# A change to a kernel

A Trainium2 kernel in raw Bass. Each change is traced through the code before it is run; then its result is given, and at the end why.

## The inputs

From the reference program:

~~~python
kernel_name = 'mk_vit_tower_d1_tok_img4096_r4_6351e1'
~~~

The reference program's inputs, by name, type and shape:

~~~text
x: float32 [32, 128, 64, 2]
L0_tok_log_dt: float32 [128]
L0_tok_B: float32 [128, 64, 2]
L0_tok_inv_A_real: float32 [128, 64]
L0_tok_A_imag: float32 [128, 64]
L0_attn_weight: float32 [1024, 1024]
L0_attn_bias: float32 [1024]
L0_ffn_W: float32 [1024, 1024]
L0_ffn_b: float32 [1024]
L0_ffn_A: float32 [4, 8, 1024]
L0_ffn_Bm: float32 [4, 1024, 8]
L0_ffn_Wr: float32 [4, 1024]
~~~

## The kernel

This version passes the check below. Parts that the changes do not touch are left out, as marked.

~~~python
from contextlib import ExitStack
from math import factorial, log, pi
import concourse.bass as bass
from concourse import mybir
F32 = mybir.dt.float32
F32R = mybir.dt.float32r
F16 = mybir.dt.float16
BF16 = mybir.dt.bfloat16
U32 = mybir.dt.uint32
ALU = mybir.AluOpType
ACT = mybir.ActivationFunctionType
AX = mybir.AxisListType
P = 128
C, H, N = 32, 128, 64
L = 1024
E, R = 4, 8
ER = E * R
G = ER + E
KB = L // P
HT = 8
TT = HT * C
TILES = H // HT
SUB = TT // P
HS = P // C
KL = 3 * ER + 2
HALF = L // 2
XSCALE = 256.0
WSCALE = 2.0 ** 14
LORA_SCALE = 2.0
EPS = 1e-5
MAGIC = 1.5 * 2.0 ** 23
TWO_PI_HI = 6.28125
TWO_PI_LO = 2 * pi - TWO_PI_HI
TURN_HI = 0.15915493667125702
TURN_LO = 1 / (2 * pi) - TURN_HI
LN2 = log(2)
LN2_HI = 0.693359375
LN2_LO = LN2 - LN2_HI
EXPS = 14
NOT_SIGN = 0x7FFFFFFF
EXPONENT = 0x7F800000
ROOT = 2.0 ** 64
SPLITS = (0, 1, 2, 3, 4, 5, 8, 6, 9, 7, 10, 11, 12, 13, 14, 15)
BELOW_PI = 3.1415925
BELOW_TWO_PI = 6.283185
NA = KB + 2
PRE = EXPS + 40
def at_least(engine, semaphore, value):
    if isinstance(value, int) and value <= 0:
        return
    engine.wait_ge(semaphore, value)
def program(nc, x, log_dt, B, inv_A_real, A_imag, attn_w, attn_b, ffn_w, ffn_b, lora_a, lora_b,
            gate_w, out):
    with ExitStack() as ctx:
        def sb(name, shape, dt=F32):
            return ctx.enter_context(nc.sbuf_tensor(name, shape, dt))
        def sem(name):
            return ctx.enter_context(nc.semaphore(name))
# ... lines 59 to 96 left out
        result = sb("result", [P, SUB, L])
        junk = sb("junk", [P, L], BF16)
        stat_1 = sb("stat_1", [P, 8])
        stat_2 = sb("stat_2", [P, 8])
# ... lines 101 to 112 left out
        def by_token(buffer, part):
            return buffer.bitcast(F16).rearrange("p (s l) -> p s l", s=2)[:, part, :]
        def x1_part(part, first=False):
            return (x2[:, 1, :] if first else x1[:, :]).bitcast(F16).rearrange("p (s k t) -> p s k t", s=2, k=KB)[:, part, :, :]
        def x2_part(i, part):
            return x2[:, i, :].bitcast(F16).rearrange("p (s k t) -> p s k t", s=2, k=KB)[:, part, :, :]
        ps_g1 = ctx.enter_context(nc.psum_tensor("ps_g1", [P, 2, HALF], F32))
        ps_g2 = ctx.enter_context(nc.psum_tensor("ps_g2", [P, 2, HALF], F32))
        ps_a = ctx.enter_context(nc.psum_tensor("ps_a", [P, 2, HALF], F32))
        ps_x = ctx.enter_context(nc.psum_tensor("ps_x", [P, HALF], F32))
        ps_p = ctx.enter_context(nc.psum_tensor("ps_p", [P, HALF], F32))
        def whole(ps):
            return ps[:, :, :].rearrange("p a b -> p (a b)")
        s_const = sem("constants_ready")
        s_small = sem("small_inputs_loaded")
# ... lines 128 to 135 left out
        s_wload = [sem(f"weight_block_loaded_{n}") for n in range(2 * KB)]
        s_wg = sem("lora_a_loaded")
        s_wgn = sem("lora_a_loaded_for_norm")
        s_norm = sem("weight_squares_summed")
        s_rows = sem("weight_row_squares_summed")
        s_diag = sem("weight_norms_read")
        s_top = sem("weight_top_over_blocks")
        s_wall = sem("weight_top_over_partitions")
        s_wt = sem("attn_weight_block_transposed")
        s_wf, s_wf_0 = sem("ffn_weight_transposed"), sem("first_ffn_rows_transposed")
        s_power = sem("weight_power_done")
        s_whi = sem("weight_hi_done")
        s_wlo = sem("weight_lo_done")
        s_wg_t = sem("lora_a_transposed")
        s_wg_hi = sem("lora_a_hi_done")
        s_wg_lo = sem("lora_a_lo_done")
        s_lb = sem("lora_b_loaded")
        s_lbn = sem("lora_b_split")
        s_lbt = sem("lora_b_transposed")
# ... lines 155 to 170 left out
        s_ssq1, s_ssq2 = sem("square_sum1_ready"), sem("square_sum2_ready")
        s_log1, s_log2 = sem("log_var1_ready"), sem("log_var2_ready")
        s_y1, s_y2 = sem("rstd_guess1_ready"), sem("rstd_guess2_ready")
# ... lines 174 to 197 left out
        def raw_block(n):
            return attn_slots[n] if n < KB else stage[:, n - KB, :]
        def attn_columns(n, part, ks):
            return (wa_hi, wa_lo)[part][:, ks, n * P:(n + 1) * P]
        def attn_pieces(n):
            ps = (ps_g1, ps_g2, ps_g1, ps_g2, ps_g2, None, ps_g2, None)[n]
            if ps is None:
                return [(ps_x[:, :], slice(0, 4)), (ps_p[:, :], slice(4, KB))]
            return [(whole(ps), slice(0, KB))]
        def ffn_split(n, part):
            if n < KB + 3:
                return by_token((h2_tok[:, 1, :], result[:, 0, :], result[:, 1, :])[n - KB], part)
            return by_token(stage[:, n - KB - 2, :], part)
        def ffn_columns(n, part):
            return (wf_hi, wf_lo)[part][:, :, (n - KB) * P:(n - KB + 1) * P]
        def split_done(n):
            return SPLITS.index(n) + 1
        area = {"y": y[:, :], "x1_tok": x1_tok[:, :], "params": params[:, :], "x1": x1[:, :],
                "m": m[:, :, :, :].rearrange("p a b c -> p (a b c)"),
                "h_tok": h_tok[:, :, :].rearrange("p a b -> p (a b)"),
                "m_im": m_im[:, :, :].rearrange("p a b -> p (a b)")}
        used = dict.fromkeys(area, 0)
        def scratch(where, *shape):
            n = 1
            for k in shape:
                n *= k
            a = area[where][:, used[where]:used[where] + n]
            used[where] += n
            assert used[where] <= area[where].shape[1], where
            if len(shape) == 3:
                return a.rearrange("p (a b c) -> p a b c", b=shape[1], c=shape[2])
            return a if len(shape) == 1 else a.rearrange("p (a b) -> p a b", b=shape[-1])
        exps = scratch("params", 2 + 5 * N)
        ldt, ia = exps[:, 0:1], exps[:, 1:1 + N]
# ... lines 232 to 253 left out
        def after(t, i):
            return (t, 1) if i == 0 else (t + 1, 0)
        def before(t, i):
            return (t - 1, 1) if i == 0 else (t, 0)
        def columns(T, i):
            return bass.ds(T * HT + HS * i, HS)
        block = ctx.enter_context(nc.Block())
        @block.sync
        def _(sp):
            for dst, src in ((ldt, log_dt.rearrange("(h a) -> h a", a=1)), (ia, inv_A_real), (ai, A_imag),
                             (bb, B)):
                sp.dma_start(dst, src).then_inc(s_small, 16)
            def load_x(T):
                at_least(sp, s_xt, T)
                for i in range(SUB):
                    for twice in range(2):
                        sp.dma_start(x_raw[:, i, twice, :], x_rows[columns(T, i), :, :]).then_inc(s_x, 16)
            def turn_weights(first, end):
                for n in range(first, end):
                    for part, ready in enumerate((s_whi, s_wlo)):
                        sp.wait_ge(ready, split_done(n))
                        sp.dma_start_transpose(ffn_columns(n, part), ffn_split(n, part))\
                            .then_inc(s_wf_0 if n == KB else s_wf, 16)
            def turn_x1(t, i):
                first = (t, i) == (0, 1)
                if first:
                    sp.wait_ge(s_wt, 5)
                else:
                    at_least(sp, s_g1, 2 * t + i)
                sp.wait_ge(s_hi1, 2 * t + i + 1)
                sp.dma_start_transpose(x1_part(0, first), by_token(x1_tok[:, :], 0)).then_inc(s_x1, 16)
                sp.wait_ge(s_lo1, 2 * t + i + 1)
                sp.dma_start_transpose(x1_part(1, first), by_token(x1_tok[:, :], 1)).then_inc(s_x1, 16)
            def turn_x2(t, i):
                if (t, i) == (0, 1):
                    sp.wait_ge(s_g1, 2)
                at_least(sp, s_g2, 2 * t + i - 1)
                sp.wait_ge(s_hi2, 2 * t + i + 1)
                sp.dma_start_transpose(x2_part(i, 0), by_token(x2_tok, 0)).then_inc(s_x2, 16)
                sp.wait_ge(s_lo2, 2 * t + i + 1)
                sp.dma_start_transpose(x2_part(i, 1), by_token(x2_tok, 1)).then_inc(s_x2, 16)
            def store(t, i):
                sp.wait_ge(s_result, 2 * t + i + 1)
                for q in range(HS):
                    sp.dma_start(out_rows[HT * t + HS * i + q, :, :], result[q * C:(q + 1) * C, i, :])\
                        .then_inc(s_out[i], 16)
            def load_lora_a(rows, landed):
                sp.dma_start(rows[0:ER, :], lora_a.rearrange("e r i -> (e r) i")).then_inc(landed, 16)
                sp.dma_start(rows[ER:G, :], gate_w).then_inc(landed, 16)
# ... lines 303 to 340 left out
            for o in range(2):
                sp.wait_ge(s_result_last, o + 1)
                for q in range(HS if o == 0 else 2):
                    sp.dma_start(out_rows[HT * t + HS + q, :, o * HALF:(o + 1) * HALF],
                                 result[q * C:(q + 1) * C, 1, o * HALF:(o + 1) * HALF]).then_inc(s_out[1], 16)
            sp.wait_ge(s_out[0], 64 * TILES)
            sp.wait_ge(s_out[1], 64 * (TILES - 1) + 128)
        @block.tensor
        def _(pe):
            def turn_x(T):
                pe.wait_ge(s_x, 64 * T + 64)
                at_least(pe, s_xt_sb, T)
                for part in range(2):
                    for i in range(SUB):
                        rows = x_raw[:, i, :, :].rearrange("p d (n r) -> p r (d n)", r=2)[:, part, :]
                        mm = pe.transpose(ps_x[:, part * TT + i * P:part * TT + (i + 1) * P], rows,
                                          ident[:, :])
                mm.then_inc(s_xt, 1)
            def s4(T, i):
                if isinstance(T, int) and (T, i) == (0, 0):
                    pe.wait_ge(s_u_0, 1)
                else:
                    pe.wait_ge(s_u, T + 1)
                pe.wait_ge(s_m, 2 * T + i + 1)
                at_least(pe, s_xn1, 2 * T + i)
                for a in range(KB):
                    for q in range(HS):
                        mm = pe.matmul(ps_a[q * C:(q + 1) * C, a // 4, (a % 4) * P:(a % 4 + 1) * P],
                                       m[:, i, q, a * C:(a + 1) * C], u[:, HS * i + q, :], start=True, stop=True)
                mm.then_inc(s_s4, 1)
            def attn_part(t, i, ks, halves=(0, 1), ps=ps_g1):
                for k in ks:
                    for part, ws in ((0, wa_hi), (0, wa_lo), (1, wa_hi)):
                        for o in halves:
                            mm = pe.matmul(ps[:, o, :], x1_part(part, ps is ps_g2)[:, k, :], ws[:, k, o * HALF:(o + 1) * HALF],
                                           start=k == 0 and part == 0 and ws is wa_hi,
                                           stop=k == KB - 1 and part == 1)
                return mm
            def attn(t, i):
                pe.wait_ge(s_x1, 32 * (2 * t + i + 1))
                at_least(pe, s_h2, 2 * t + i)
                attn_part(t, i, range(KB)).then_inc(s_g1, 1)
            def add_squares(rows, ps_low, ps_high, first, last):
                for k in range(KB):
                    part = rows[:, k * P:(k + 1) * P]
                    mm = pe.matmul((ps_low, ps_high)[k // 4][:, k % 4 * P:(k % 4 + 1) * P], part, part,
                                   start=first and k % 4 == 0, stop=last and k % 4 == 3)
                return mm
            def square_attn(first, end):
                for n in range(first, end):
                    pe.wait_ge(s_wload[n], 16)
                    mm = add_squares(raw_block(n), ps_g2[:, 0, :], ps_g2[:, 1, :], n == 0, n == KB - 1)
                if end == KB:
                    mm.then_inc(s_norm, 1)
            def square_ffn(first, end):
                for n in range(first, end):
                    pe.wait_ge(s_wload[n], 16)
                    add_squares(raw_block(n), ps_x, ps_p, n == KB, False)
            def square_lora_a():
                pe.wait_ge(s_wgn, 32)
                add_squares(wg_norm_rows, ps_x, ps_p, False, True).then_inc(s_norm, 1)
            def turn_weight(n):
                for ps, ks in attn_pieces(n):
                    for k in range(ks.start, ks.stop):
                        mm = pe.transpose(ps[:, (k - ks.start) * P:(k - ks.start + 1) * P],
                                          raw_block(n)[:, k * P:(k + 1) * P], ident[:, :])
                mm.then_inc(s_wt, 1)
            def project(t, i):
                pe.wait_ge(s_x2, 32 * (2 * t + i + 1))
                at_least(pe, s_lora_sb, 2 * t + i)
                x2_hi, x2_lo = x2_part(i, 0), x2_part(i, 1)
                for k in range(KB):
                    pe.matmul(ps_p[:, 0:2 * G], x2_hi[:, k, :], wg[:, k, :, :].rearrange("p a b -> p (a b)"),
                              start=k == 0, stop=False)
                    mm = pe.matmul(ps_p[:, 0:G], x2_lo[:, k, :], wg_hi[:, k, :], start=False, stop=k == KB - 1)
                mm.then_inc(s_proj, 1)
            def ffn_part(t, i, ks):
                if 0 in ks:
                    at_least(pe, s_result, 2 * t + i)
                x2_hi, x2_lo = x2_part(i, 0), x2_part(i, 1)
                for k in ks:
                    for xs, ws in ((x2_hi, wf_hi), (x2_hi, wf_lo), (x2_lo, wf_hi)):
                        for o in range(2):
                            pe.matmul(ps_g2[:, o, :], xs[:, k, :], ws[:, k, o * HALF:(o + 1) * HALF],
                                      start=k == 0 and xs is x2_hi and ws is wf_hi, stop=False)
            def turn_lora(t, i):
                pe.wait_ge(s_soft, 6 * (2 * t + i) + 6)
                pe.transpose(ps_p[0:KL, P:2 * P], lora_split[:, :].bitcast(F32), ident[:, :])\
                    .then_inc(s_lora_t, 1)
            def ffn_end(t, i):
                pe.wait_ge(s_lora_sb, 2 * t + i + 1)
                for o in range(2):
                    mm = pe.matmul(ps_g2[:, o, :], lora_t[:, :], lb[:, o * HALF:(o + 1) * HALF],
                                   start=False, stop=True)
                mm.then_inc(s_g2, 1)
            def turn_lora_a():
                pe.wait_ge(s_wg, 32)
                for k in range(KB):
                    mm = pe.transpose(ps_p[:, k * G:(k + 1) * G], wg_rows[:, k * P:(k + 1) * P], ident[0:G, 0:G])
                mm.then_inc(s_wg_t, 1)
            def turn_lora_b():
                pe.wait_ge(s_lbn, 3)
                pe.wait_ge(s_h2, 1)
                for o in range(2):
                    for j in range(4):
                        mm = pe.transpose(ps_g1[0:KL, o, j * P:(j + 1) * P], lbn[:, 4 * o + j, :].bitcast(F32),
                                          ident[:, :])
                    mm.then_inc(s_lbt, 1)
# ... lines 449 to 454 left out
            square_attn(2, KB)
            turn_x(0)
            pe.wait_ge(s_pre_act, 6)
            for first, dst, ready in ((0, ps_g1, PRE - 1), (N, ps_a, PRE)):
                pe.wait_ge(s_pre_dve, ready)
                for a in range(KB):
                    mm = pe.transpose(dst[:, a // 4, (a % 4) * P:(a % 4 + 1) * P], qn[:, a, first:first + 2 * N],
# ... lines 462 to 465 left out
            pe.wait_ge(s_xt_sb, 1)
            pe.wait_ge(s_pre_act, 3)
            square_ffn(KB, KB + 2)
            pe.wait_ge(s_diag, 1)
            turn_weight(1)
            pe.wait_ge(s_q, 2)
            s4(0, 0)
            square_ffn(KB + 2, KB + 4)
            square_lora_a()
            pe.wait_ge(s_wlo, split_done(0))
            turn_weight(2)
            pe.wait_ge(s_wlo, split_done(1))
            turn_weight(3)
            pe.wait_ge(s_wlo, split_done(3))
            turn_weight(4)
            pe.wait_ge(s_diag, 2)
            turn_weight(5)
            pe.wait_ge(s_wlo, split_done(4))
            turn_weight(6)
            pe.wait_ge(s_x1, 32)
            attn_part(0, 0, range(0, 4), (0,))
            s4(0, 1)
            pe.wait_ge(s_wlo, split_done(5))
            turn_weight(7)
            attn_part(0, 0, range(4, KB), (0,))
            pe.wait_ge(s_wlo, split_done(7))
            attn_part(0, 0, range(KB), (1,)).then_inc(s_g1, 1)
            turn_x(1)
            turn_lora_a()
            pe.wait_ge(s_x1, 64)
            attn_part(0, 1, range(KB), ps=ps_g2).then_inc(s_g1, 1)
            turn_lora_b()
            pe.wait_ge(s_wg_hi, 1)
            pe.wait_ge(s_wg_lo, 1)
            project(0, 0)
            pe.wait_ge(s_lb_sb, 2)
            pe.wait_ge(s_wf_0, 32)
            pe.wait_ge(s_wf, 32 * (KB - 1))
            pe.wait_ge(s_h2, 2)
            def ffn(t, i):
                ffn_part(t, i, range(0, 6))
                turn_lora(t, i)
                ffn_part(t, i, range(6, KB))
                ffn_end(t, i)
            def step(t, i):
                b = before(t, i)
                s4(*after(t, i))
                attn(t, i)
                project(*b)
                ffn(*b)
            ffn(0, 0)
            s4(1, 0)
            project(0, 1)
            ffn(0, 1)
            turn_x(2)
            s4(1, 1)
            attn(1, 0)
            step(1, 1)
            with pe.Fori(2, TILES - 1) as t:
                turn_x(t + 1)
                step(t, 0)
                step(t, 1)
            t = TILES - 1
            step(t, 0)
            attn(t, 1)
            project(t, 0)
            ffn_part(t, 0, range(0, 6))
            turn_lora(t, 0)
            ffn_part(t, 0, range(6, KB))
            ffn_end(t, 0)
            project(t, 1)
            pe.wait_ge(s_h2, 2 * TILES)
            for o in range(2):
                cols = slice(o * HALF, (o + 1) * HALF)
                for k in range(KB):
                    if (o, k) == (0, 6):
                        turn_lora(t, 1)
                    for part, ws in ((0, wf_hi), (0, wf_lo), (1, wf_hi)):
                        pe.matmul(ps_g1[:, o, :], x2_part(1, part)[:, k, :], ws[:, k, cols],
                                  start=k == 0 and part == 0 and ws is wf_hi, stop=False)
                pe.wait_ge(s_lora_sb, 2 * TILES)
                pe.matmul(ps_g1[:, o, :], lora_t[:, :], lb[:, cols], start=False, stop=True).then_inc(s_g2_last, 1)
        @block.scalar
        def _(act):
            def copy_x(T):
                act.wait_ge(s_xt, T + 1)
                at_least(act, s_terms, 4 * T)
                act.activation(x_t[:, :, :].rearrange("p a b -> p (a b)"), ps_x[:, :], ACT.Copy)\
                    .then_inc(s_xt_sb, 1)
            def phases(T):
                at_least(act, s_frac, T)
                for k in range(HT):
                    a = act.activation(phase[:, k, :], steps_b[:, :], ACT.Identity,
                                       scale=z_turn[:, bass.ds(T * HT + k, 1)], bias=quarter[:, :])
                a.then_inc(s_quarter, 1)
            def first_decays(half):
                for k in range(HS * half, HS * half + HS):
                    a = act.activation(decay[:, k, :], steps_b[:, :], ACT.Exp, scale=z_re[:, k:k + 1])
                a.then_inc((s_decay_0, s_decay)[half], 1)
            def decays(T):
                act.wait_ge(s_u, T)
                for k in range(HT):
                    a = act.activation(decay[:, k, :], steps_b[:, :], ACT.Exp,
                                       scale=z_re[:, bass.ds(T * HT + k, 1)])
                a.then_inc(s_decay, 1)
            def sines(T):
                act.wait_ge(s_frac, T + 1)
                act.activation(turn[:, :, :], turn[:, :, :], ACT.Sin, scale=-BELOW_TWO_PI).then_inc(s_sin, 1)
                act.preload_act_table_set("natural_log_exp_and_others")
            def square_1(T, i):
                act.wait_ge(s_nm1, 2 * T + i + 1)
                act.activation(junk[:, :], whole(ps_a), ACT.Square, bias=stat_1[:, 1:2],
                               accum_out=stat_1[:, 2:3]).then_inc(s_ssq1, 1)
            def square_2(t, i):
                act.wait_ge(s_nm2, 2 * t + i + 1)
                act.activation(junk[:, :], h2_tok[:, i, :], ACT.Square, bias=stat_2[:, 1:2],
                               accum_out=stat_2[:, 2:3]).then_inc(s_ssq2, 1)
            def rstd_guess(T, i, stat, ready, log, done):
                act.wait_ge(ready, 2 * T + i + 1)
                act.activation(stat[:, 3:4], stat[:, 2:3], ACT.Ln, bias=eps[:, :], scale=1 / L).then_inc(log, 1)
                act.wait_ge(log, 2 * T + i + 1)
                act.activation(stat[:, 4:5], stat[:, 3:4], ACT.Exp, scale=-0.5).then_inc(done, 1)
            def high_1(T, i):
                act.wait_ge(s_xn1, 2 * T + i + 1)
                at_least(act, s_x1, 32 * (2 * T + i))
                act.activation(by_token(x1_tok[:, :], 0), y[:, :], ACT.Copy).then_inc(s_hi1, 1)
            def high_2(t, i):
                act.wait_ge(s_xn2, 2 * t + i + 1)
                at_least(act, s_x2, 32 * (2 * t + i))
                act.activation(by_token(x2_tok, 0), xn[:, :], ACT.Copy).then_inc(s_hi2, 1)
            def gate_exp(t, i):
                act.wait_ge(s_soft, 6 * (2 * t + i) + 2)
                act.activation(gates[:, :], proj[:, ER:G], ACT.Exp, scale=unscale[:, 1:2], bias=stat_g[:, 1:2],
                               accum_out=stat_g[:, 2:3]).then_inc(s_gexp, 1)
            def square_rows(*blocks):
                for n in blocks:
                    act.wait_ge(s_wload[n], 16)
                    at_least(act, s_rows, n - KB - KB // 2)
                    act.activation(junk[:, :], raw_block(n), ACT.Square,
                                   accum_out=norms[:, n - KB:n - KB + 1]).then_inc(s_rows, 1)
            def attn_hi(*blocks):
                for n in blocks:
                    act.wait_ge(s_power, 5)
                    act.wait_ge(s_wt, n + 1)
                    for ps, ks in attn_pieces(n):
                        a = act.activation(attn_columns(n, 0, ks), ps.rearrange("p (k o) -> p k o", o=P), ACT.Copy,
                                           scale=scale[:, 0:1])
                    a.then_inc(s_whi, 1)
            def ffn_hi(*blocks):
                for n in blocks:
                    act.wait_ge(s_power, 10)
                    if n < KB + 3:
                        act.wait_ge(s_wt, (2, 6, 7)[n - KB])
                    else:
                        act.wait_ge(s_wlo, split_done(n - 2))
                    act.activation(ffn_split(n, 0), raw_block(n), ACT.Copy, scale=scale[:, 1:2]).then_inc(s_whi, 1)
            act.preload_act_table_set("exp_and_others")
            act.wait_ge(s_fill, 1)
            act.wait_ge(s_small, 64)
            act.wait_ge(s_pre_dve, EXPS + 1)
            act.activation(th, zr[:, 0, :], ACT.Tanh, scale=0.5).then_inc(s_pre_act, 1)
            act.activation(ex, zr[:, 0, :], ACT.Exp).then_inc(s_pre_act, 1)
            act.wait_ge(s_pre_pe, 1)
            act.activation(z_re[:, :], ps_p[:, 0:P], ACT.Copy).then_inc(s_pre_act, 1)
# ... lines 630 to 656 left out
            attn_hi(0, 1)
            square_1(0, 0)
            rstd_guess(0, 0, stat_1, s_ssq1, s_log1, s_y1)
            square_rows(12, 13)
            high_1(0, 0)
            attn_hi(2, 3)
            square_rows(14, 15)
            attn_hi(4, 5)
            ffn_hi(8)
            attn_hi(6)
            ffn_hi(9)
            attn_hi(7)
            act.wait_ge(s_rows, KB // 2)
            square_1(0, 1)
            rstd_guess(0, 1, stat_1, s_ssq1, s_log1, s_y1)
            ffn_hi(10)
            high_1(0, 1)
            ffn_hi(11, 12, 13)
            copy_x(1)
            square_2(0, 0)
            rstd_guess(0, 0, stat_2, s_ssq2, s_log2, s_y2)
            ffn_hi(14)
            act.wait_ge(s_wlo, split_done(8))
            high_2(0, 0)
            ffn_hi(15)
            act.wait_ge(s_wg_t, 1)
            act.activation(wg_hi, ps_p[:, 0:KB * G].rearrange("p (k o) -> p k o", o=G), ACT.Copy,
                           scale=scale[:, 1:2]).then_inc(s_wg_hi, 1)
            phases(1)
            square_2(0, 1)
            rstd_guess(0, 1, stat_2, s_ssq2, s_log2, s_y2)
            for o in range(2):
                act.wait_ge(s_lbt, o + 1)
                act.activation(lb[:, o * HALF:(o + 1) * HALF], ps_g1[0:KL, o, :], ACT.Copy).then_inc(s_lb_sb, 1)
            gate_exp(0, 0)
            high_2(0, 1)
            decays(1)
            sines(1)
            square_1(1, 0)
            rstd_guess(1, 0, stat_1, s_ssq1, s_log1, s_y1)
            gate_exp(0, 1)
            high_1(1, 0)
            phases(2)
            decays(2)
            copy_x(2)
            def step(t, i, waves):
                n = after(t, i)
                square_1(*n)
                rstd_guess(*n, stat_1, s_ssq1, s_log1, s_y1)
                high_1(*n)
                if waves:
                    sines(t + 1)
                square_2(t, i)
                rstd_guess(t, i, stat_2, s_ssq2, s_log2, s_y2)
                gate_exp(*before(t, i))
                high_2(t, i)
            square_1(1, 1)
            rstd_guess(1, 1, stat_1, s_ssq1, s_log1, s_y1)
            high_1(1, 1)
            sines(2)
            square_2(1, 0)
            rstd_guess(1, 0, stat_2, s_ssq2, s_log2, s_y2)
            high_2(1, 0)
            step(1, 1, False)
            with act.Fori(2, TILES - 1) as t:
                phases(t + 1)
                decays(t + 1)
                copy_x(t + 1)
                step(t, 0, True)
                step(t, 1, False)
            t = TILES - 1
            step(t, 0, False)
            square_2(t, 1)
            rstd_guess(t, 1, stat_2, s_ssq2, s_log2, s_y2)
            gate_exp(t, 0)
            high_2(t, 1)
            gate_exp(t, 1)
            act.wait_ge(s_result_last, 2)
            for q in range(2, HS):
# ... lines 736 to 747 left out
            def top_over_partitions(k):
                pool.wait_ge(s_top, k + 1)
                pool.partition_all_reduce(top[:, k, 1:2], top[:, k, 0:1], P, bass.bass_isa.ReduceOp.max)\
                    .then_inc(s_wall, 1)
# ... lines 752 to 754 left out
        def _(dve):
            done = [0]
            def link(op, *args, **kwargs):
                at_least(dve, s_pre_dve, done[0])
                done[0] += 1
                op(*args, **kwargs).then_inc(s_pre_dve, 1)
            def tt(o, a, b, op):
                link(dve.tensor_tensor, o, a, b, op)
# ... lines 763 to 836 left out
            assert done[0] == PRE
            def round_turns(T):
                dve.wait_ge(s_quarter, T + 1)
                dve.tensor_scalar(turn[:, :, :], phase[:, :, :], MAGIC, MAGIC, ALU.add, ALU.subtract)\
                    .then_inc(s_round, 1)
                dve.wait_ge(s_round, T + 1)
                dve.tensor_tensor(turn[:, :, :], turn[:, :, :], phase[:, :, :], ALU.subtract).then_inc(s_frac, 1)
            def make_u(T):
                dve.wait_ge(s_sin, T + 1)
                dve.wait_ge(s_decay, T + 1)
                at_least(dve, s_s4, 2 * T)
                dve.tensor_tensor(u[:, :, :], decay[:, :, :], turn[:, :, :], ALU.mult).then_inc(s_u, 1)
            def make_first_u(half):
                heads = slice(HS * half, HS * half + HS)
                dve.wait_ge(s_sin, 1)
                dve.wait_ge((s_decay_0, s_decay)[half], 1)
                dve.tensor_tensor(u[:, heads, :], decay[:, heads, :], turn[:, heads, :], ALU.mult)\
                    .then_inc((s_u_0, s_u)[half], 1)
            def make_m(T, i):
                J = 2 * T + i
                dve.wait_ge(s_xt_sb, T + 1)
                at_least(dve, s_s4, J - 1)
                if isinstance(T, int):
                    at_least(dve, s_m, J)
                for part, dst in enumerate((m[:, i, :, :], m_im[:, :, :])):
                    c = x_t[:, part, i * P:(i + 1) * P].rearrange("p (h c) -> p h c", h=HS)\
                        .unsqueeze(2).broadcast_to((P, HS, KB, C))
                    f = (q1, q2)[part][:, :, columns(T, i)].rearrange("p a h -> p h a")\
                        .unsqueeze(3).broadcast_to((P, HS, KB, C))
                    if isinstance(T, int) and J == 0:
                        dve.wait_ge(s_q, part + 1)
                    dve.tensor_tensor(dst.rearrange("p h (a c) -> p h a c", a=KB), c, f, ALU.mult)\
                        .then_inc(s_terms, 1)
                dve.wait_ge(s_terms, 2 * J + 2)
                dve.tensor_tensor(m[:, i, :, :], m[:, i, :, :], m_im[:, :, :], ALU.add).then_inc(s_m, 1)
            def keep_h(T, i):
                J = 2 * T + i
                dve.wait_ge(s_s4, J + 1)
                dve.scalar_tensor_tensor(out=h_tok[:, i, :], in0=whole(ps_a), scalar=1.0, in1=bias_bc[:, :],
                                         op0=ALU.mult, op1=ALU.add, accum_out=stat_1[:, 0:1]).then_inc(s_htok, 1)
                dve.wait_ge(s_htok, J + 1)
                dve.tensor_scalar(stat_1[:, 1:2], stat_1[:, 0:1], -1 / L, bias_stat[:, 3:4], ALU.mult, ALU.add)\
                    .then_inc(s_nm1, 1)
# ... lines 880 to 891 left out
            def normalise_1(T, i):
                J = 2 * T + i
                newton(J, stat_1, s_y1, s_nw1)
                at_least(dve, s_lo1, J)
                dve.tensor_scalar(y[:, :], whole(ps_a), stat_1[:, 1:2], stat_1[:, 7:8],
                                  ALU.add, ALU.mult).then_inc(s_xn1, 1)
            def low_1(T, i):
                dve.wait_ge(s_hi1, 2 * T + i + 1)
                at_least(dve, s_x1, 32 * (2 * T + i))
                dve.tensor_tensor(by_token(x1_tok[:, :], 1), y[:, :], by_token(x1_tok[:, :], 0), ALU.subtract)\
                    .then_inc(s_lo1, 1)
            def keep_h2(t, i, ps=ps_g1):
                j = 2 * t + i
                dve.wait_ge(s_g1, j + 1)
                at_least(dve, s_result, j - 1)
                dve.scalar_tensor_tensor(out=h2_tok[:, i, :], in0=whole(ps), scalar=unscale[:, 0:1],
                                         in1=h_tok[:, i, :], op0=ALU.mult, op1=ALU.add,
                                         accum_out=stat_2[:, 0:1]).then_inc(s_h2, 1)
                dve.wait_ge(s_h2, j + 1)
                dve.tensor_scalar(stat_2[:, 1:2], stat_2[:, 0:1], -1 / L, None, ALU.mult).then_inc(s_nm2, 1)
            def normalise_2(t, i):
                j = 2 * t + i
                newton(j, stat_2, s_y2, s_nw2)
                at_least(dve, s_lo2, j)
                dve.tensor_scalar(xn[:, :], h2_tok[:, i, :], stat_2[:, 1:2], stat_2[:, 7:8], ALU.add, ALU.mult)\
                    .then_inc(s_xn2, 1)
            def low_2(t, i):
                dve.wait_ge(s_hi2, 2 * t + i + 1)
                at_least(dve, s_x2, 32 * (2 * t + i))
                dve.tensor_tensor(by_token(x2_tok, 1), xn[:, :], by_token(x2_tok, 0), ALU.subtract)\
                    .then_inc(s_lo2, 1)
            def gate_begin(t, i):
                k = 6 * (2 * t + i)
                dve.wait_ge(s_proj, 2 * t + i + 1)
                dve.tensor_copy(proj[:, :], ps_p[:, 0:G]).then_inc(s_proj_sum, 1)
                dve.wait_ge(s_proj_sum, 2 * (2 * t + i) + 1)
                dve.tensor_tensor(proj[:, :], proj[:, :], ps_p[:, G:2 * G], ALU.add).then_inc(s_proj_sum, 1)
                dve.wait_ge(s_proj_sum, 2 * (2 * t + i) + 2)
                dve.tensor_reduce(stat_g[:, 0:1], proj[:, ER:G], AX.X, ALU.max).then_inc(s_soft, 1)
                dve.wait_ge(s_soft, k + 1)
                dve.tensor_scalar(stat_g[:, 1:2], stat_g[:, 0:1], unscale[:, 1:2], -1.0, ALU.mult, ALU.mult)\
                    .then_inc(s_soft, 1)
            def gate_end(t, i):
                k = 6 * (2 * t + i)
                dve.wait_ge(s_gexp, 2 * t + i + 1)
                dve.reciprocal(stat_g[:, 3:4], stat_g[:, 2:3]).then_inc(s_soft, 1)
                dve.wait_ge(s_soft, k + 3)
                dve.scalar_tensor_tensor(out=lora[:, :].rearrange("p (e r) -> p e r", e=E),
                                         in0=proj[:, 0:ER].rearrange("p (e r) -> p e r", e=E),
                                         scalar=stat_g[:, 3:4],
                                         in1=gates[:, :].unsqueeze(2).broadcast_to((P, E, R)), op0=ALU.mult,
                                         op1=ALU.mult).then_inc(s_soft, 1)
                dve.wait_ge(s_soft, k + 4)
                at_least(dve, s_lora_t, 2 * t + i)
                dve.tensor_copy(lora_split[:, 0:2 * ER].rearrange("p (a b) -> p a b", a=2),
                                lora[:, :].unsqueeze(1).broadcast_to((P, 2, ER))).then_inc(s_soft, 1)
                dve.wait_ge(s_soft, k + 5)
                dve.tensor_tensor(lora_split[:, 2 * ER:3 * ER], lora[:, :],
                                  lora_split[:, 0:ER].bitcast(F32), ALU.subtract).then_inc(s_soft, 1)
            def copy_lora(t, i):
                dve.wait_ge(s_lora_t, 2 * t + i + 1)
                at_least(dve, s_g2, 2 * t + i)
                dve.tensor_copy(lora_t[:, :], ps_p[0:KL, P:2 * P]).then_inc(s_lora_sb, 1)
            def finish(t, i):
                dve.wait_ge(s_g2, 2 * t + i + 1)
                at_least(dve, s_out[i], 64 * t)
                dve.scalar_tensor_tensor(out=result[:, i, :], in0=whole(ps_g2), scalar=unscale[:, 1:2],
                                         in1=h2_tok[:, i, :], op0=ALU.mult, op1=ALU.add).then_inc(s_result, 1)
# ... lines 960 to 982 left out
                    .then_inc(s_power, 1)
                dve.wait_ge(s_power, 5 * k + 2)
                dve.reciprocal(sc, pw).then_inc(s_power, 1)
                dve.wait_ge(s_power, 5 * k + 3)
                dve.tensor_scalar(sc, sc, WSCALE / ROOT, None, ALU.mult).then_inc(s_power, 1)
                dve.tensor_scalar(un, pw, ROOT / (WSCALE * XSCALE), None, ALU.mult).then_inc(s_power, 1)
                dve.wait_ge(s_power, 5 * k + 5)
            def attn_lo(*blocks):
                for n in blocks:
                    dve.wait_ge(s_whi, split_done(n))
                    for ps, ks in attn_pieces(n):
                        a = dve.scalar_tensor_tensor(out=attn_columns(n, 1, ks),
                                                     in0=ps.rearrange("p (k o) -> p k o", o=P), scalar=scale[:, 0:1],
                                                     in1=attn_columns(n, 0, ks), op0=ALU.mult, op1=ALU.subtract)
                    a.then_inc(s_wlo, 1)
            def ffn_lo(*blocks):
                for n in blocks:
                    dve.wait_ge(s_whi, split_done(n))
                    dve.scalar_tensor_tensor(out=ffn_split(n, 1), in0=raw_block(n), scalar=scale[:, 1:2],
                                             in1=ffn_split(n, 0), op0=ALU.mult, op1=ALU.subtract).then_inc(s_wlo, 1)
            def finish_last(o):
                cols = slice(o * HALF, (o + 1) * HALF)
                dve.wait_ge(s_g2_last, o + 1)
                at_least(dve, s_out[1], 64 * (TILES - 1))
                dve.scalar_tensor_tensor(out=result[:, 1, cols], in0=ps_g1[:, o, :], scalar=unscale[:, 1:2],
                                         in1=h2_tok[:, 1, cols], op0=ALU.mult, op1=ALU.add)\
                    .then_inc(s_result_last, 1)
            def split_lora_b():
# ... lines 1011 to 1019 left out
                dve.tensor_tensor(lbn[:, :, KL - 1:KL], lbb.unsqueeze(2), lbn[:, :, KL - 2:KL - 1].bitcast(F32),
                                  ALU.subtract).then_inc(s_lbn, 1)
            round_turns(0)
            dve.wait_ge(s_pre_dve, PRE)
            weight_norms(0, [whole(ps_g2)])
# ... lines 1025 to 1031 left out
            dve.wait_ge(s_bias_dve, 2)
            keep_h(0, 0)
            attn_lo(0, 1)
            normalise_1(0, 0)
            low_1(0, 0)
            attn_lo(2, 3)
            dve.wait_ge(s_lo1, 1)
            weight_norms(1, [ps_x[:, :], ps_p[:, :]])
            make_first_u(1)
            split_scales(1)
            attn_lo(4)
            make_m(0, 1)
            attn_lo(5)
            ffn_lo(8)
            attn_lo(6)
            keep_h(0, 1)
            ffn_lo(9)
            attn_lo(7)
            normalise_1(0, 1)
            ffn_lo(10)
            low_1(0, 1)
            ffn_lo(11, 12)
            split_lora_b()
            dve.tensor_scalar(lora_split[:, KL - 2:KL], ones[:, 0:2], scale[:, 1:2], XSCALE, ALU.mult, ALU.mult)\
                .then_inc(s_lbn, 1)
            ffn_lo(13)
            keep_h2(0, 0)
            ffn_lo(14)
            normalise_2(0, 0)
            ffn_lo(15)
            low_2(0, 0)
            dve.wait_ge(s_wg_hi, 1)
            dve.scalar_tensor_tensor(out=wg_lo, in0=ps_p[:, 0:KB * G].rearrange("p (k o) -> p k o", o=G),
                                     scalar=scale[:, 1:2], in1=wg_hi, op0=ALU.mult, op1=ALU.subtract)\
                .then_inc(s_wg_lo, 1)
            make_m(1, 0)
            round_turns(1)
            dve.wait_ge(s_wf_0, 32)
            keep_h2(0, 1, ps_g2)
            gate_begin(0, 0)
            normalise_2(0, 1)
            gate_end(0, 0)
            low_2(0, 1)
            make_u(1)
            copy_lora(0, 0)
            make_m(1, 1)
            finish(0, 0)
            keep_h(1, 0)
            gate_begin(0, 1)
            normalise_1(1, 0)
            gate_end(0, 1)
            low_1(1, 0)
            copy_lora(0, 1)
            def step(t, i, following, waves):
                n, b = after(t, i), before(t, i)
                finish(t - 1, i)
                keep_h(*n)
                if following:
                    make_m(t + 1, i)
                normalise_1(*n)
                if waves:
                    round_turns(t + 1)
                low_1(*n)
                if waves:
                    make_u(t + 1)
                keep_h2(t, i)
                gate_begin(*b)
                normalise_2(t, i)
                gate_end(*b)
                low_2(t, i)
                copy_lora(*b)
            finish(0, 1)
            keep_h(1, 1)
            make_m(2, 0)
            normalise_1(1, 1)
            round_turns(2)
            low_1(1, 1)
            make_u(2)
            keep_h2(1, 0)
            normalise_2(1, 0)
            low_2(1, 0)
            keep_h(2, 0)
            make_m(2, 1)
            normalise_1(2, 0)
            low_1(2, 0)
            keep_h2(1, 1)
            gate_begin(1, 0)
            normalise_2(1, 1)
            gate_end(1, 0)
            low_2(1, 1)
            copy_lora(1, 0)
            with dve.Fori(2, TILES - 1) as t:
                step(t, 0, True, True)
                step(t, 1, True, False)
            t = TILES - 1
            step(t, 0, False, False)
            finish(t - 1, 1)
            keep_h2(t, 1)
            gate_begin(t, 0)
            normalise_2(t, 1)
            gate_end(t, 0)
            low_2(t, 1)
            copy_lora(t, 0)
            finish(t, 0)
            gate_begin(t, 1)
            gate_end(t, 1)
            copy_lora(t, 1)
            finish_last(0)
            finish_last(1)
_INS = ["x", "L0_tok_log_dt", "L0_tok_B", "L0_tok_inv_A_real", "L0_tok_A_imag", "L0_attn_weight",
        "L0_attn_bias", "L0_ffn_W", "L0_ffn_b", "L0_ffn_A", "L0_ffn_Bm", "L0_ffn_Wr"]
def kernel(**inputs):
    import numpy as np
    import concourse.bacc as bacc
    from concourse.bass_utils import run_bass_kernel_spmd
    nc = bacc.Bacc("TRN2", target_bir_lowering=False, num_devices=1)
    arrays, args = {}, []
    for name in _INS:
        a = np.ascontiguousarray(inputs[name])
        arrays[f"in_{name}"] = a
        args.append(nc.dram_tensor(f"in_{name}", a.shape, mybir.dt.from_np(a.dtype), kind="ExternalInput").ap())
    args.append(nc.dram_tensor("out", (C, H, L), F32, kind="ExternalOutput").ap())
    program(nc, *args)
    result = run_bass_kernel_spmd(nc, [arrays], core_ids=[0])
    return result.results[0]["out"]
~~~

## The check

Each version is built for the chip and then run in the instruction-level simulator with its race detector on. The run must end, and the outputs must be finite and agree with the reference within bounds. A version can fail by a data race, a semaphore race, a deadlock, NaN or inf, wrong values, a read of memory that it has not written, or a refusal by the build. The simulator fills memory that was never written with NaN and refuses most reads of bytes that still belong to an earlier tile.

## Change 1, to the kernel above

~~~diff
--- before.py
+++ after.py
@@ -142,7 +142,8 @@
         s_top = sem("weight_top_over_blocks")
         s_wall = sem("weight_top_over_partitions")
         s_wt = sem("attn_weight_block_transposed")
-        s_wf, s_wf_0 = sem("ffn_weight_transposed"), sem("first_ffn_rows_transposed")
+        s_wf_0 = sem("first_ffn_rows_transposed")
+        s_wf = [sem("ffn_weight_half_0_transposed"), sem("ffn_weight_half_1_transposed")]
         s_power = sem("weight_power_done")
         s_whi = sem("weight_hi_done")
         s_wlo = sem("weight_lo_done")
@@ -273,7 +274,7 @@
                     for part, ready in enumerate((s_whi, s_wlo)):
                         sp.wait_ge(ready, split_done(n))
                         sp.dma_start_transpose(ffn_columns(n, part), ffn_split(n, part))\
-                            .then_inc(s_wf_0 if n == KB else s_wf, 16)
+                            .then_inc(s_wf_0 if n == KB else s_wf[n // 4 - 2], 16)
             def turn_x1(t, i):
                 first = (t, i) == (0, 1)
                 if first:
@@ -414,13 +415,13 @@
                               start=k == 0, stop=False)
                     mm = pe.matmul(ps_p[:, 0:G], x2_lo[:, k, :], wg_hi[:, k, :], start=False, stop=k == KB - 1)
                 mm.then_inc(s_proj, 1)
-            def ffn_part(t, i, ks):
+            def ffn_part(t, i, ks, halves=(0, 1)):
                 if 0 in ks:
                     at_least(pe, s_result, 2 * t + i)
                 x2_hi, x2_lo = x2_part(i, 0), x2_part(i, 1)
                 for k in ks:
                     for xs, ws in ((x2_hi, wf_hi), (x2_hi, wf_lo), (x2_lo, wf_hi)):
-                        for o in range(2):
+                        for o in halves:
                             pe.matmul(ps_g2[:, o, :], xs[:, k, :], ws[:, k, o * HALF:(o + 1) * HALF],
                                       start=k == 0 and xs is x2_hi and ws is wf_hi, stop=False)
             def turn_lora(t, i):
@@ -500,28 +501,26 @@
             project(0, 0)
             pe.wait_ge(s_lb_sb, 2)
             pe.wait_ge(s_wf_0, 32)
-            pe.wait_ge(s_wf, 32 * (KB - 1))
+            pe.wait_ge(s_wf[0], 96)
             pe.wait_ge(s_h2, 2)
-            def ffn(t, i):
-                ffn_part(t, i, range(0, 6))
-                turn_lora(t, i)
-                ffn_part(t, i, range(6, KB))
-                ffn_end(t, i)
+            ffn_part(0, 0, range(KB), (0,))
+            pe.wait_ge(s_wf[1], 128)
+            ffn_part(0, 0, range(0, 3), (1,))
+            s4(1, 0)
+            ffn_part(0, 0, range(3, 6), (1,))
+            turn_lora(0, 0)
+            ffn_part(0, 0, range(6, KB), (1,))
+            ffn_end(0, 0)
             def step(t, i):
                 b = before(t, i)
                 s4(*after(t, i))
                 attn(t, i)
                 project(*b)
-                ffn(*b)
-            ffn(0, 0)
-            s4(1, 0)
-            project(0, 1)
-            ffn(0, 1)
-            turn_x(2)
-            s4(1, 1)
-            attn(1, 0)
-            step(1, 1)
-            with pe.Fori(2, TILES - 1) as t:
+                ffn_part(*b, range(0, 6))
+                turn_lora(*b)
+                ffn_part(*b, range(6, KB))
+                ffn_end(*b)
+            with pe.Fori(1, TILES - 1) as t:
                 turn_x(t + 1)
                 step(t, 0)
                 step(t, 1)
@@ -672,33 +671,29 @@
             ffn_hi(10)
             high_1(0, 1)
             ffn_hi(11, 12, 13)
+            phases(1)
             copy_x(1)
+            ffn_hi(14)
             square_2(0, 0)
             rstd_guess(0, 0, stat_2, s_ssq2, s_log2, s_y2)
-            ffn_hi(14)
+            ffn_hi(15)
             act.wait_ge(s_wlo, split_done(8))
             high_2(0, 0)
-            ffn_hi(15)
             act.wait_ge(s_wg_t, 1)
             act.activation(wg_hi, ps_p[:, 0:KB * G].rearrange("p (k o) -> p k o", o=G), ACT.Copy,
                            scale=scale[:, 1:2]).then_inc(s_wg_hi, 1)
-            phases(1)
-            square_2(0, 1)
-            rstd_guess(0, 1, stat_2, s_ssq2, s_log2, s_y2)
+            decays(1)
+            sines(1)
             for o in range(2):
                 act.wait_ge(s_lbt, o + 1)
                 act.activation(lb[:, o * HALF:(o + 1) * HALF], ps_g1[0:KL, o, :], ACT.Copy).then_inc(s_lb_sb, 1)
+            square_2(0, 1)
+            rstd_guess(0, 1, stat_2, s_ssq2, s_log2, s_y2)
             gate_exp(0, 0)
             high_2(0, 1)
-            decays(1)
-            sines(1)
             square_1(1, 0)
             rstd_guess(1, 0, stat_1, s_ssq1, s_log1, s_y1)
-            gate_exp(0, 1)
             high_1(1, 0)
-            phases(2)
-            decays(2)
-            copy_x(2)
             def step(t, i, waves):
                 n = after(t, i)
                 square_1(*n)
@@ -710,15 +705,7 @@
                 rstd_guess(t, i, stat_2, s_ssq2, s_log2, s_y2)
                 gate_exp(*before(t, i))
                 high_2(t, i)
-            square_1(1, 1)
-            rstd_guess(1, 1, stat_1, s_ssq1, s_log1, s_y1)
-            high_1(1, 1)
-            sines(2)
-            square_2(1, 0)
-            rstd_guess(1, 0, stat_2, s_ssq2, s_log2, s_y2)
-            high_2(1, 0)
-            step(1, 1, False)
-            with act.Fori(2, TILES - 1) as t:
+            with act.Fori(1, TILES - 1) as t:
                 phases(t + 1)
                 decays(t + 1)
                 copy_x(t + 1)
@@ -1045,8 +1032,8 @@
             ffn_lo(8)
             attn_lo(6)
             keep_h(0, 1)
+            attn_lo(7)
             ffn_lo(9)
-            attn_lo(7)
             normalise_1(0, 1)
             ffn_lo(10)
             low_1(0, 1)
@@ -1057,6 +1044,7 @@
             ffn_lo(13)
             keep_h2(0, 0)
             ffn_lo(14)
+            round_turns(1)
             normalise_2(0, 0)
             ffn_lo(15)
             low_2(0, 0)
@@ -1065,23 +1053,18 @@
                                      scalar=scale[:, 1:2], in1=wg_hi, op0=ALU.mult, op1=ALU.subtract)\
                 .then_inc(s_wg_lo, 1)
             make_m(1, 0)
-            round_turns(1)
             dve.wait_ge(s_wf_0, 32)
             keep_h2(0, 1, ps_g2)
             gate_begin(0, 0)
+            make_u(1)
+            gate_end(0, 0)
             normalise_2(0, 1)
-            gate_end(0, 0)
+            make_m(1, 1)
             low_2(0, 1)
-            make_u(1)
+            keep_h(1, 0)
             copy_lora(0, 0)
-            make_m(1, 1)
-            finish(0, 0)
-            keep_h(1, 0)
-            gate_begin(0, 1)
             normalise_1(1, 0)
-            gate_end(0, 1)
             low_1(1, 0)
-            copy_lora(0, 1)
             def step(t, i, following, waves):
                 n, b = after(t, i), before(t, i)
                 finish(t - 1, i)
@@ -1100,27 +1083,7 @@
                 gate_end(*b)
                 low_2(t, i)
                 copy_lora(*b)
-            finish(0, 1)
-            keep_h(1, 1)
-            make_m(2, 0)
-            normalise_1(1, 1)
-            round_turns(2)
-            low_1(1, 1)
-            make_u(2)
-            keep_h2(1, 0)
-            normalise_2(1, 0)
-            low_2(1, 0)
-            keep_h(2, 0)
-            make_m(2, 1)
-            normalise_1(2, 0)
-            low_1(2, 0)
-            keep_h2(1, 1)
-            gate_begin(1, 0)
-            normalise_2(1, 1)
-            gate_end(1, 0)
-            low_2(1, 1)
-            copy_lora(1, 0)
-            with dve.Fori(2, TILES - 1) as t:
+            with dve.Fori(1, TILES - 1) as t:
                 step(t, 0, True, True)
                 step(t, 1, True, False)
             t = TILES - 1
~~~

### Trace

1. Hunks in order.
 - `s_wf` becomes two semaphores; `turn_weights` increments `s_wf[n // 4 - 2]`.
 - `ffn_part` gains `halves`, selecting banks of `ps_g2`.
 - PE: `ffn(0, 0)` is done by half, with `s4(1, 0)` inside it. The peeled steps go and `Fori` starts at 1.
 - ACT: `phases(1)`, `decays(1)`, `sines(1)`, `ffn_hi(15)` and `square_2(0, 1)` move; `Fori` starts at 1.
 - DVE: `attn_lo(7)` goes ahead of `ffn_lo(9)` (both increment `s_wlo`). `round_turns(1)`, `make_u(1)` and `make_m(1, 1)` move; `Fori` starts at 1.

2. Do the new counts fit? For n = 9, 10, 11, `n // 4 - 2` is 0: three blocks, two transposes, 16 each, so 96. For n = 12 to 15 it is 1: 8 × 16 = 128. Both waits ask for the full total, which is what the Trainium skill's DMA page requires before data counts as landed. Block 8 stays on `s_wf_0` (32). Half 0 of the columns is blocks 8 to 11 and half 1 is 12 to 15, so each wait covers what its half reads.

3. Does the split `ffn_part` accumulate properly? HALF is 512 fp32, so each `ps_g2[:, o, :]` is one bank. `start` is set at k = 0, `x2_hi`, `wf_hi`, once per half. For half 1, ranges 0–3, 3–6 and 6–8 continue one group; `s4(1, 0)` between them writes `ps_a`. The PSUM page of the Trainium skill confines the clearing to one bank. The earlier reader of `ps_g2`, `keep_h2(0, 1, ps_g2)`, is covered by `pe.wait_ge(s_h2, 2)`.

4. Can `s4(1, 0)` inside the ffn block stop the engines? It needs `s_u` 2, `s_m` 3, `s_xn1` 2.
 - `make_first_u(1)` gives `s_u` 1 and `make_u(1)` gives 2. `make_u(1)` needs `s_sin` 2 and `s_decay` 2 from ACT, which stand before the `lb` copies.
 - `sines(1)` needs `s_frac` 2 from `round_turns(1)`, now after `ffn_lo(14)`. That needs `s_quarter` 2, from `phases(1)` ahead of `copy_x(1)`.
 - `gate_end(0, 0)` needs `gate_exp(0, 0)`, after `square_2(0, 1)`, whose `s_nm2` 2 comes from the earlier `keep_h2(0, 1, ps_g2)`.
 - `keep_h(1, 0)` wants `s_s4` 3; PE issues that before `turn_lora(0, 0)`, and `copy_lora(0, 0)` follows `keep_h`.
 No cycle shows.

5. First loop trip, t = 1. PE: `turn_x(2)` wants `s_x` 192 and `s_xt_sb` 2; `s4(1, 1)` wants `s_m` 4 and `s_xn1` 3; then `attn(1, 0)`, `project(0, 1)`, ffn(0, 1), whose `s_result` 1 is met by `finish(0, 0)` at the head of the DVE trip. ACT: `copy_x(2)` wants `s_xt` 3 and `s_terms` 8, met by the peeled `make_m(1, 0)` and `make_m(1, 1)`. DVE: `keep_h(1, 1)` wants `s_s4` 4; `make_m(2, 0)` wants `s_xt_sb` 3. The symbolic T skips the `s_m` wait, but `keep_h(1, 1)` has seen `s_s4` 4, and `s4(1, 1)` waited for `s_m` 4, so the last read of `m_im` is over. A middle trip, t = 7, has the same offsets; the last, t = 14, hands over to t = 15 with `make_m(15, ·)` done. The loop is consistent, apart from where the omitted SP lines place `load_x(2)` and the stores.

6. Do the moved waves overwrite live data? `phases(1)` waits `s_frac` 1, `decays(1)` waits `s_u` 1, `make_u(1)` waits `s_s4` 2. `round_turns(1)` rewrites `turn` after `make_first_u`, behind its wait for `s_quarter` 2 from `phases(1)`, which ACT issues after a wait for `s_wlo` 9, a count that DVE raises after `make_first_u(1)`. `ffn_hi(15)` writes `stage[:, 5]`, raw block 13, after `split_done(13)` = 14. Possible aliases lie in omitted declarations and are not assumed.

7. What does the swap do to `s_wlo`? `SPLITS` is unchanged: `split_done(9)` = 9, `split_done(7)` = 10. The DVE order is now 0, 1, 2, 3, 4, 5, 8, 6, 7, 9. So `attn_lo(7)` raises `s_wlo` to 9 and `ffn_lo(9)` raises it to 10. A wait for 9 no longer means that block 9 is done. Three readers of the count need a look.

8. PE: `pe.wait_ge(s_wlo, split_done(7))` asks for 10, which comes after both, so `wa_lo` for block 7 is ready and `ps_x`/`ps_p` are free for `turn_x(1)` and `turn_lora_a`. Correct, only later than the swap could have allowed.

9. ACT: `ffn_hi(11)` waits for `split_done(9)` = 9 and writes `stage[:, 1]`, which is `raw_block(9)`, read by `ffn_lo(9)`. That wait can pass early, but `high_1(0, 1)` stands before it on ACT and waits `s_xn1` 2. `normalise_1(0, 1)` follows `ffn_lo(9)` on DVE, whose queue the skill calls strict FIFO, with `newton` between them. The overwrite is kept back by `act.wait_ge(s_xn1, 2 * T + i + 1)`.

10. SP: in `turn_weights`, n = 9, part 1, the code does `sp.wait_ge(ready, split_done(n))` with `s_wlo` ≥ 9, then transposes `ffn_split(9, 1)`, the low half of `result[:, 0, :]`. `ffn_lo(9)` writes exactly those bytes as `out=ffn_split(n, 1)`. With `s_wlo` = 9 from `attn_lo(7)`, that write has not begun. The high-part wait, `s_whi` ≥ 9, covers only ACT's write. So the printed wait permits the DMA to read bytes that DVE is still to write.

11. Could another SP wait close it? A `turn_x1(0, 1)` issued first would, through `s_lo1` 2, behind `ffn_lo(9)`. The order of these SP calls is in lines 303 to 340, left out. Both halves of block 9 used to be ready before `x1_tok` for (0, 1), so an early call is plausible but not shown.

12. Forecast: loops, halves and DMA counts hold. The fault that stands is the stale mapping of `SPLITS` for blocks 7 and 9: SP's transpose of the low half of block 9 races with `ffn_lo(9)` on `result[:, 0, :]`. It would be met as an unordered read and write, ahead of any wrong value. The omitted SP order leaves real room for a pass.

Verdict before the run: it fails with a data race (chance of passing: 40 in 100).

### Result

The version failed with a data race.

~~~text
RaceCondition: Single-core race (core 0)
READ(result) without proper synchronization with prior op WRITE(result) which is DVE instruction #110, but this READ is only synchronized with DVE instructions through #109. The current op is SDMA packets on HWDGE queue of SP (qSPDynamicHW) engines 0,1,2,3,4,5,6,7,8,9,10,11,12,13,14,15 (#47 on engine 0).
Prior Instruction I-2562 : DVE TensorScalarPtr wait:S[weight_hi_done]>=9 out=[dt.float16@result_set+1024:[[4096, 128], [1, 1024]]] in=[dt.float32@stage_set+1024:[[8192, 128], [1, 1024]], dt.float32@scale_set+1:[[2, 128], [1, 1]], dt.float16@result_set:[[4096, 128], [1, 1024]]] op0=AluOpType.mult reverse0=False op1=AluOpType.subtract reverse1=False apply_transpose=False is_tensor_scalar_addr=False is_scalar_tensor_tensor=True is_tensor_tensor_scan=False negate_second_output=False  update:S[weight_lo_done]++1
Current Instruction I-110 :  SP DmaTransposeAnt wait:S[weight_lo_done]>=9 out=[dt.float16@wf_lo_set+128:[[8192, 128], [1024, 8], [1, 128]]] in=[dt.float16@result_set+1024:[[4096, 128], [1, 1024]]] tile_src_rows=16 tile_src_cols=128  update:S[ffn_weight_half_0_transposed]+=16
~~~

## Trying a fix

Steps 7 and 10 found it: I-110 waits `weight_lo_done` >= 9, reached at DVE #109, `attn_lo(7)`; I-2562, `ffn_lo(9)`, is #110. `SPLITS` must follow the new order; since `split_done` also serves `s_whi`, ACT must swap too. The early waits for 9 in step 9 are then mended.

~~~diff
--- before.py
+++ after.py
@@ -41,5 +41,5 @@
 EXPONENT = 0x7F800000
 ROOT = 2.0 ** 64
-SPLITS = (0, 1, 2, 3, 4, 5, 8, 6, 9, 7, 10, 11, 12, 13, 14, 15)
+SPLITS = (0, 1, 2, 3, 4, 5, 8, 6, 7, 9, 10, 11, 12, 13, 14, 15)
 BELOW_PI = 3.1415925
 BELOW_TWO_PI = 6.283185
@@ -664,6 +664,6 @@
             ffn_hi(8)
             attn_hi(6)
+            attn_hi(7)
             ffn_hi(9)
-            attn_hi(7)
             act.wait_ge(s_rows, KB // 2)
             square_1(0, 1)
~~~

Block 7 becomes count 9 and block 9 count 10 on both semaphores, so SP and `ffn_hi(11)` wait for the proper write. `ffn_hi(9)` now stands behind `s_wt` 8; `turn_weight(7)` needs only `s_wlo` 6 and `s4(0, 1)`, so no cycle shows. The risk is a second fault in the moved waves or shortened prologue, through aliases, literal counts or SP order in left-out lines; a pass is more likely than not. Chance of passing: 70 in 100.

The patched version passed the check.

The run bears out the cause and shows no second fault; the patched version was not run on a chip. The patch cures the fault and keeps the DVE swap. It gives up ACT's `ffn_hi(9)` ahead of `attn_hi(7)`; a separate position table for `s_wlo` would keep it. "needs only `s_wlo` 6 and `s4(0, 1)`" is false: `pe.wait_ge(s_x1, 32)` also stands before `turn_weight(7)`. The other hunks were not tested alone.

## Why change 1 failed

The rule comes from the code: a wait on a shared semaphore covers a block by itself only if its count is at least the block's place in the order in which the engine issues the increments. A table gives that exact place only if it matches this order; a larger count covers the block too, as in step 8, if it can be reached without later work of the waiting engine, and a smaller one needs another wait, as in step 9. Before the change `ffn_lo(9)` came ahead of `attn_lo(7)` on DVE, as in `SPLITS`, so the count SP waited for meant block 9.

A chip could be harmed too: the printed wait lets the DMA fetch bytes that DVE has not yet written.

The trace in hindsight. Steps 7 and 10 decided it. Recounted, 96 and 128 for `s_wf`, and `s_x` 192, `s_s4` 3 and `s_terms` 8 in steps 4 and 5 hold.

Step 10 is false in one phrase: "that write has not begun". The wait promises only that block 7 and the blocks before it in DVE's order finished; `ffn_lo(9)` may be under way. What is missing is its completion.

Step 11 left open whether unprinted SP order closes the gap; the message settles that it does not. Steps 5, 6 and 12 also leave omitted lines open, and the patched version passed without a change there.

To carry over. When instructions that increment one shared semaphore are reordered, recompute every wait that turns a position in that order into a count. Where two engines share one position table, check each engine's issue order against it separately.
